# A change to a kernel

A Trainium2 kernel in Tile for eight cores. Each change is traced through the code before it is run; then its result is given, and at the end why.

## The inputs

From the reference program:

~~~python
kernel_name = 'mk_xattn_seq_d1_seqx_r4_edb9d5'
~~~

The reference program's inputs, by name, type and shape, before any split over the cores:

~~~text
x: bfloat16 [8, 256, 256]
ctx_1024: bfloat16 [8, 256, 256]
mask_BxSxS2_fk0: bfloat16 [8, 256, 256]
L0_xattn_Wq: bfloat16 [256, 256]
L0_xattn_bq: bfloat16 [256]
L0_xattn_Wk: bfloat16 [256, 256]
L0_xattn_bk: bfloat16 [256]
L0_xattn_Wv: bfloat16 [256, 256]
L0_xattn_bv: bfloat16 [256]
L0_xattn_Wo: bfloat16 [256, 256]
L0_xattn_bo: bfloat16 [256]
L0_xattn_Wg: bfloat16 [256, 256]
L0_xattn_bg: bfloat16 [256]
L0_xattn_W1: bfloat16 [1024, 256]
L0_xattn_b1: bfloat16 [1024]
L0_xattn_W2: bfloat16 [256, 1024]
L0_xattn_b2: bfloat16 [256]
L0_xattn_g1: bfloat16 [256]
L0_xattn_be1: bfloat16 [256]
L0_xattn_g2: bfloat16 [256]
L0_xattn_be2: bfloat16 [256]
~~~

## The kernel

This version passes the check below.

~~~python
from contextlib import ExitStack
import concourse.bass as bass
import concourse.tile as tile
from concourse import mybir
from concourse.masks import make_identity
from concourse.libnrt import CoreAddress, get_dma_mask_from_physical
from concourse.replica_groups import logical_to_physical_core_id
F32 = mybir.dt.float32
BF = mybir.dt.bfloat16
ACT = mybir.ActivationFunctionType
ALU = mybir.AluOpType
ENG = mybir.EngineType
PFX = "L0_xattn_"
GROUPS = [list(range(8))]
LOW, MIN_RC, MAX_RC = 1.0e-34, 1.0e-34, 1.0e33
SHIFT = -74.0
def mask_to_rank0(rank):
    return get_dma_mask_from_physical(logical_to_physical_core_id(rank, 0), logical_to_physical_core_id(0, 0))
def input_shard_spec():
    b = (("core_a", "core_b", "hbm"), None, None)
    return {"x": b, "ctx_1024": b, "mask_BxSxS2_fk0": b}
def kernel(tc, ins, outs):
    nc = tc.nc
    out = outs[0]
    W = {k: ins[PFX + k] for k in ("Wq", "bq", "Wk", "bk", "Wv", "bv", "Wo", "bo", "Wg", "bg", "W1", "b1", "W2", "b2", "g1", "be1", "g2", "be2")}
    with ExitStack() as st:
        cp = st.enter_context(tc.sbuf_pool(name="const", bufs=1))
        wk = st.enter_context(tc.sbuf_pool(name="work", bufs=2))
        pp = st.enter_context(tc.sbuf_pool(name="pexp", bufs=4))
        ps = st.enter_context(tc.psum_pool(name="ps", bufs=1))
        res = cp.tile([128, 2, 256], BF, name="res")
        with tc.manual_schedule(engines={ENG.Pool, ENG.PE, ENG.Activation, ENG.DVE}):
            last, good, redo = compute(nc, tc, ins, W, cp, wk, pp, ps, res)
        tc.hold_ready_signals(GROUPS, behind=last.ins)
        res2 = cp.tile([128, 2, 256], BF, name="res2")
        ok = nc.values_load(good[0:1, 0:1], min_val=0, max_val=1)
        with tc.If(ok < 1):
            redo(res2)
        fine = nc.values_load(good[0:1, 0:1], engines=(ENG.Pool, ENG.SP), min_val=0, max_val=1)
        with tc.If(fine < 1):
            nc.sync.dma_start(out=res[:], in_=res2[:])
        every = [cp.tile([128, 8, 256], BF, name=f"every{s}") for s in range(2)]
        n_inc = sum(bin(mask_to_rank0(r)).count("1") for r in range(1, 8))
        with tc.collective(replica_groups=GROUPS, shared_outs=[e[:] for e in every], sems=2) as cc:
            for s in range(2):
                for arm in tc.SwitchCoreId([ENG.Pool, ENG.SP], n=512):
                    rank = arm.logical % 8
                    if rank == 0:
                        if s == 0:
                            cc.wait_entry_barrier(synchronizes=[e[:] for e in every])
                        nc.sync.dma_start(out=out[0, s * 128:(s + 1) * 128, :], in_=res[:, s, :])
                        cc.wait_inc(cc.sems[s], n_inc, acquire=[every[s][:]])
                        nc.sync.dma_start(out=out[1:8, s * 128:(s + 1) * 128, :].rearrange("b p d -> p b d"), in_=every[s][:, 1:8, :])
                    else:
                        base = arm.logical - rank
                        tp = logical_to_physical_core_id(base, arm.node_id_4)
                        tgt = CoreAddress.from_physical(tp)
                        cc.remote_dma(every[s][:, rank, :], res[:, s, :], remote_sem=cc.sems[s], pid=tgt.pnc, routing_id=tgt.rid,
                                      dma_engine_mask=get_dma_mask_from_physical(arm.pa.phys, tp))
def compute(nc, tc, ins, W, cp, wk, pp, ps, res):
    V, A, P, T = nc.vector, nc.scalar, nc.gpsimd, nc.tensor
    mm = T.matmul
    x_sb = cp.tile([128, 2, 256], BF, name="x_sb")
    nc.sync.dma_start(out=x_sb[:, 0, :], in_=ins["x"][0, :128, :])
    A.dma_start(out=x_sb[:, 1, :], in_=ins["x"][0, 128:, :])
    m_sb = cp.tile([128, 2, 256], BF, name="m_sb")
    nc.sync.dma_start(out=m_sb[:], in_=ins["mask_BxSxS2_fk0"][0].rearrange("(s p) t -> p s t", p=128))
    A.preload_act_table_set("natural_log_exp_and_others")
    WT = {}
    for n, src, kk, oo in (("Wq", W["Wq"][:, :], 2, 256), ("Wk", W["Wk"][:, :], 2, 256), ("Wv", W["Wv"][:, :], 2, 256), ("Wo", W["Wo"][:, :], 2, 256),
                           ("ctx", ins["ctx_1024"][0], 2, 256), ("Wg", W["Wg"][:, :], 2, 256), ("W1", W["W1"][:, :], 2, 1024), ("W2", W["W2"][:, :], 8, 256)):
        WT[n] = cp.tile([128, kk, oo], BF, name=n + "T")
        nc.sync.dma_start_transpose(out=WT[n][:], in_=src)
    count = [0]
    def bank(i, shape, dt, name):
        count[0] += 1
        return ps.tile(shape, dt, name=f"{name}_{count[0]}", offset=2048 * i)
    z = cp.tile([128, 128], BF, name="z")
    V.memset(z[:], 0.0)
    def keep_busy(n, b=0, w=4):
        wps = bank(b, [128, w, 128], F32, "wps")
        for _ in range(n):
            mm(wps[:], lhsT=z[:], rhs=z[:, None, :].to_broadcast([128, w, 128]), start=True, stop=True)
    keep_busy(6)
    keep_busy(1, 0, 2)
    par = [cp.tile([6 - 2 * g, 128], BF, name=f"par{g}") for g in range(2)]
    bt = cp.tile([128, 1792], BF, name="bt")
    V.memset(bt[:], 0.0)
    BO = {"bv": 0, "bo": 256, "b2": 512, "b1": 768}
    rows = {"g1": (0, 0), "be1": (0, 2), "bq": (0, 4), "g2": (1, 0), "be2": (1, 2)}
    def load_par(n):
        g, r = rows[n]
        P.dma_start(out=par[g][r:r + 2, :], in_=W[n][:].rearrange("(k p) -> k p", p=128))
    def load_bias(n):
        P.dma_start(out=bt[0:1, BO[n]:BO[n] + W[n].shape[0]], in_=W[n][:].rearrange("(o d) -> o d", o=1))
    for n in ("g1", "be1", "bq"):
        load_par(n)
    ident = cp.tile([128, 128], BF, name="ident")
    iot = cp.tile([128, 8], mybir.dt.int32, name="iot")
    P.iota(iot[:], pattern=[[-16, 8]], base=0, channel_multiplier=1)
    make_identity(nc, ident[:])
    va = cp.tile([128, 2, 16, 17], BF, name="va")
    low = cp.tile([128, 16, 17], BF, name="low")
    big = cp.tile([128, 128], BF, name="big")
    pmx = [cp.tile([128, 4, 128], BF, name=f"pmx{i}") for i in range(2)]
    def pool_loads(names):
        for n in names:
            if n == "bg":
                P.dma_start(out=bt[1:2, 256:512], in_=W["bg"][:].rearrange("(o d) -> o d", o=1))
            elif n in rows:
                load_par(n)
            else:
                load_bias(n)
    def pool_constants():
        P.memset(va[:, :, :, 16:17], 1.0)
        P.memset(low[:], 0.0)
        P.memset(low[0:1, :, 16:17], LOW)
        P.tensor_copy(pmx[0][:], pm[:, 0:4, None].to_broadcast([128, 4, 128]))
        P.tensor_scalar(big[:], ident[:], 4.0e9, None, op0=ALU.mult)
    pool_loads(("bv",))
    pm = cp.tile([128, 8], F32, name="pm")
    ge = cp.tile([128, 8], F32, name="ge")
    V.tensor_scalar(ge[:], iot[:], 0, None, op0=ALU.is_ge)
    V.tensor_scalar(pm[:], iot[:], 15, None, op0=ALU.is_le)
    V.tensor_tensor(pm[:], pm[:], ge[:], op=ALU.mult)
    c_neg1e9 = cp.tile([128, 1], F32, name="c_neg1e9")
    V.memset(c_neg1e9[:], -1.0e9)
    c_eps = cp.tile([128, 1], F32, name="c_eps")
    V.memset(c_eps[:], 1e-5)
    c_mhalf = cp.tile([128, 1], F32, name="c_mhalf")
    V.memset(c_mhalf[:], -0.5)
    ones = cp.tile([128, 128], BF, name="ones")
    V.memset(ones[:], 1.0)
    A.activation(pmx[1][:], pm[:, 4:8, None].to_broadcast([128, 4, 128]), ACT.Identity)
    sel2 = cp.tile([128, 128], BF, name="sel2")
    def bias(ps, n):
        mm(ps, lhsT=sel2[:], rhs=bt[:, BO[n]:BO[n] + 256], start=True, stop=False)
    def biasT(ps, n, o, first):
        mm(ps, lhsT=bt[:, BO[n] + o:BO[n] + o + 128], rhs=sel2[:, :ps.shape[-1]], start=first, stop=False)
    mv = cp.tile([128, 2, 2], F32, name="mv1")
    st1 = cp.tile([128, 2, 6], F32, name="st1")
    rstd1 = cp.tile([128, 2, 1], F32, name="rstd1")
    def ln1_stats(s):
        V.bn_stats(st1[:, s, :], x_sb[:, s, :])
    def ln1_aggr(s):
        V.bn_aggr(mv[:, s, :], st1[:, s, :])
        A.activation(rstd1[:, s, :], mv[:, s, 1:2], ACT.Ln, bias=c_eps[:], scale=1.0)
        A.activation(rstd1[:, s, :], rstd1[:, s, :], ACT.Exp, scale=-0.5)
    mneg = cp.tile([128, 2, 256], BF, name="mneg")
    ln1_stats(0)
    V.tensor_scalar(sel2[:], iot[:, 0:1].to_broadcast([128, 128]), 1, None, op0=ALU.is_le)
    ln1_aggr(0)
    ln1_stats(1)
    ln1_aggr(1)
    V.tensor_scalar(mneg[:], m_sb[:], -1.0, None, op0=ALU.add)
    pool_loads(("bo", "bg", "g2", "be2", "b1", "b2"))
    pool_constants()
    wT = cp.tile([128, 2, 256], BF, name="wT")
    mT_ps = bank(4, [128, 2, 256], BF, "mT_ps")
    for q in range(2):
        for t in range(2):
            T.transpose(mT_ps[:, t, q * 128:(q + 1) * 128], m_sb[:, q, t * 128:(t + 1) * 128], ident[:])
    w0 = cp.tile([128, 2], BF, name="w0")
    prm = [cp.tile([128, 6 - 2 * g], F32, name=f"prm{g}") for g in range(2)]
    pps = [None, None]
    def tr_prm(g):
        n = par[g].shape[0]
        pps[g] = bank(5 - g, [128, n], BF, "pps")
        T.transpose(pps[g][:], par[g][:], ident[:n, :n])
    def make_prm(g):
        V.tensor_copy(prm[g][:], pps[g][:])
    def col(n, i):
        g, r = rows[n]
        return prm[g][:, r + i:r + i + 1]
    tr_prm(0)
    keep_busy(1, 0, 2)
    xh = cp.tile([128, 2, 256], BF, name="xh")
    psT = [[bank(6 - 4 * s + k, [128, 128], BF, "psT") for k in range(2)] for s in range(2)]
    xnT = cp.tile([128, 2, 256], BF, name="xnT")
    qT = cp.tile([128, 2, 256], BF, name="qT")
    kT = cp.tile([128, 2, 256], BF, name="kT")
    qm = cp.tile([128, 2, 16, 128], BF, name="qm")
    def ln1(s):
        V.tensor_scalar(xh[:, s, :], x_sb[:, s, :], mv[:, s, 0:1], rstd1[:, s, :], op0=ALU.subtract, op1=ALU.mult)
        for k in range(2):
            T.transpose(psT[s][k][:], xh[:, s, k * 128:(k + 1) * 128], ident[:])
    def ln1_evac(s):
        A.activation(xnT[:, 0, s * 128:(s + 1) * 128], psT[s][0][:], ACT.Identity, bias=col("be1", 0), scale=col("g1", 0))
        V.tensor_scalar(xnT[:, 1, s * 128:(s + 1) * 128], psT[s][1][:], col("g1", 1), col("be1", 1), op0=ALU.mult, op1=ALU.add)
    def proj(o, n, m, ss=slice(0, 256)):
        for k in range(2):
            mm(o, lhsT=WT[n][:, k, m * 128:(m + 1) * 128], rhs=xnT[:, k, ss], start=(k == 0), stop=(k == 1))
    ln1(0)
    A.activation(wT[:, :, 0:128], mT_ps[:, :, 0:128], ACT.Exp, bias=c_neg1e9[:], scale=1.0e9)
    make_prm(0)
    zs = bank(0, [128, 1], F32, "zs")
    xs = bank(1, [128, 2], F32, "xs")
    rz = cp.tile([128, 1], F32, name="rz")
    g1z = cp.tile([128, 2], F32, name="g1z")
    xm = cp.tile([128, 2], BF, name="xm")
    ln1(1)
    V.tensor_scalar(w0[:], wT[:, :, 0], 1.0e-6, None, op0=ALU.max)
    for t in range(2):
        mm(zs[:], lhsT=ones[:], rhs=w0[:, t:t + 1], start=(t == 0), stop=(t == 1))
    for k in range(2):
        for t in range(2):
            mm(xs[:, k:k + 1], lhsT=xh[:, t, k * 128:(k + 1) * 128], rhs=w0[:, t:t + 1], start=(t == 0), stop=(t == 1))
    ln1_evac(0)
    V.reciprocal(rz[:], zs[:])
    ln1_evac(1)
    A.activation(wT[:, :, 128:256], mT_ps[:, :, 128:256], ACT.Exp, bias=c_neg1e9[:], scale=1.0e9)
    V.tensor_scalar(g1z[:], prm[0][:, 0:2], rz[:], -1.0, op0=ALU.mult, op1=ALU.mult)
    V.tensor_tensor(g1z[:], xs[:], g1z[:], op=ALU.mult)
    V.tensor_tensor(xm[:], g1z[:], prm[0][:, 2:4], op=ALU.subtract)
    q00 = bank(0, [128, 128], F32, "q")
    q01 = bank(6, [128, 128], F32, "q")
    q1 = bank(7, [128, 256], F32, "q")
    k0 = bank(1, [128, 256], F32, "k")
    k1 = bank(4, [128, 256], F32, "k")
    km = bank(5, [128, 2], F32, "km")
    proj(q00[:], "Wq", 0, slice(0, 128))
    for h in range(0, 4, 2):
        V.scalar_tensor_tensor(qm[:, 0, h:h + 2, :], q00[:, None, :].to_broadcast([128, 2, 128]), col("bq", 0),
                               pm[:, h:h + 2, None].to_broadcast([128, 2, 128]), op0=ALU.add, op1=ALU.mult)
    proj(k0[:], "Wk", 0)
    for m2 in range(2):
        for k in range(2):
            mm(km[:, m2:m2 + 1], lhsT=WT["Wk"][:, k, m2 * 128:(m2 + 1) * 128], rhs=xm[:, k:k + 1], start=(k == 0), stop=(k == 1))
    proj(q01[:], "Wq", 0, slice(128, 256))
    proj(q1[:], "Wq", 1)
    proj(k1[:], "Wk", 1)
    vps = bank(5, [128, 2, 256], F32, "v_")
    def make_v(t):
        bias(vps[:, t, :], "bv")
        for k in range(2):
            mm(vps[:, t, :], lhsT=xnT[:, k, t * 128:(t + 1) * 128], rhs=WT["Wv"][:, k, :], start=False, stop=(k == 1))
    def make_qm(s, h, n, eng=V):
        return eng.tensor_tensor(qm[:, s, h:h + n, :], qT[:, h // 8, None, s * 128:(s + 1) * 128].to_broadcast([128, n, 128]), pmx[h % 8 // 4][:, :n, :], op=ALU.mult)
    nkm = cp.tile([128, 2], F32, name="nkm")
    A.activation(nkm[:], km[:], ACT.Identity)
    A.activation(kT[:, 0, :], k0[:], ACT.Identity, bias=nkm[:, 0:1], scale=1.0)
    A.activation(qT[:, 0, 0:128], q00[:], ACT.Identity, bias=col("bq", 0), scale=1.0)
    A.activation(qT[:, 0, 128:256], q01[:], ACT.Identity, bias=col("bq", 0), scale=1.0)
    V.tensor_scalar(qT[:, 1, :], q1[:], col("bq", 1), None, op0=ALU.add)
    scs, pvs, pw = {}, {}, {}
    ON_PE = (7,)
    def scores(c):
        s, c4 = c // 4, c % 4
        m = c4 // 2
        scs[c] = bank(2 * (c % 2), [128, 2, 512], F32, "sc")
        for t in range(2):
            o = scs[c][:, t, :].rearrange("p (h s) -> p h s", h=4)
            tt = slice(t * 128, (t + 1) * 128)
            if c == 0:
                continue
            mm(o, lhsT=kT[:, m, tt], rhs=qm[:, s, 4 * c4:4 * c4 + 4, :], start=True, stop=(c not in ON_PE))
            if c in ON_PE:
                mm(o, lhsT=mneg[:, s, tt], rhs=big[:, None, :].to_broadcast([128, 4, 128]), start=False, stop=True)
        if c == 0:
            for t in range(2):
                for h in range(0, 4, 2):
                    o = scs[c][:, t, :].rearrange("p (h s) -> p h s", h=4)
                    mm(o[:, h:h + 2, :], lhsT=kT[:, 0, t * 128:(t + 1) * 128], rhs=qm[:, 0, h:h + 2, :], start=True, stop=True)
    def expo(c):
        pw[c] = pp.tile([128, 2, 4, 128], BF, name="p")
        for ts in ((0, 2),) if c in range(1, 7) else ((0, 1), (1, 2)):
            A.activation(pw[c][:, ts[0]:ts[1]].rearrange("p t h s -> p t (h s)"), scs[c][:, ts[0]:ts[1], :], ACT.Exp, bias=SHIFT, scale=0.25)
    def mul(c):
        s = c // 4
        if c in ON_PE:
            return
        w = pp.tile([128, 2, 4, 128], BF, name="pw")
        V.tensor_tensor(w[:], pw[c][:], wT[:, :, None, s * 128:(s + 1) * 128].to_broadcast([128, 2, 4, 128]), op=ALU.mult)
        pw[c] = w
    def pv0(s):
        pvs[s] = bank(6 + s, [128, 16, 17], F32, "pv")
        mm(pvs[s][:], lhsT=sel2[:], rhs=low[:], start=True, stop=False)
    def pvm(c):
        s, c4 = c // 4, c % 4
        for j in range(4):
            h = 4 * c4 + j
            for t in range(2):
                mm(pvs[s][:, h, :], lhsT=pw[c][:, t, j, :], rhs=va[:, t, h, :], start=False, stop=(c4 == 3 and j == 3 and t == 1))
    X = [{}, {}]
    def pre(s, half):
        ss = slice(s * 128, (s + 1) * 128)
        if half == 0:
            X[s]["pr"] = bank(4 + s, [128, 256], F32, "pr")
            bias(X[s]["pr"][:], "bo")
            mm(X[s]["pr"][:], lhsT=ident[:], rhs=x_sb[:, s, :], start=False, stop=False)
        else:
            for k in range(2):
                mm(X[s]["pr"][:], lhsT=WT["ctx"][:, k, ss], rhs=WT["Wg"][:, k, :], start=False, stop=False)
    def norm(s):
        o = X[s]["o"] = wk.tile([128, 16, 16], BF, name="o")
        rc = wk.tile([128, 16, 1], F32, name="rc")
        V.reciprocal(rc[:], pvs[s][:, :, 16:17])
        X[s]["rc"] = rc
        V.tensor_tensor(o[:], pvs[s][:, :, 0:16], rc[:].to_broadcast([128, 16, 16]), op=ALU.mult)
    def oT(s):
        oT_ps = X[s]["oT_ps"] = bank(6, [128, 2, 128], BF, "oT_ps")
        of = X[s]["o"][:].rearrange("p h d -> p (h d)")
        for k in range(2):
            T.transpose(oT_ps[:, k, :], of[:, k * 128:(k + 1) * 128], ident[:])
    def oT_evac(s):
        t = X[s]["oT"] = wk.tile([128, 2, 128], BF, name="oT")
        V.tensor_copy(t[:], X[s]["oT_ps"][:])
    def wo(s):
        for k in range(2):
            mm(X[s]["pr"][:], lhsT=X[s]["oT"][:, k, :], rhs=WT["Wo"][:, k, :], start=False, stop=(k == 1))
    def stats(s):
        st6 = wk.tile([128, 6], F32, name="st6")
        V.bn_stats(st6[:], X[s]["pr"][:])
        X[s]["mv"] = wk.tile([128, 2], F32, name="mv2")
        V.bn_aggr(X[s]["mv"][:], st6[:])
    def rstd(s):
        r = X[s]["rstd"] = wk.tile([128, 1], F32, name="rstd")
        if s == 0:
            P.tensor_tensor(r[:], X[s]["mv"][:, 1:2], c_eps[:], op=ALU.add)
            P.tensor_tensor(r[:], r[:], c_mhalf[:], op=ALU.pow)
        else:
            A.activation(r[:], X[s]["mv"][:, 1:2], ACT.Ln, bias=c_eps[:], scale=1.0)
            A.activation(r[:], r[:], ACT.Exp, scale=-0.5)
    def t2(s):
        t = X[s]["t2"] = wk.tile([128, 256], F32, name="t2")
        A.activation(t[:], X[s]["pr"][:], ACT.Identity)
    def t2h(s):
        t = X[s]["t2h"] = wk.tile([128, 256], BF, name="t2h")
        for k in range(2):
            kc = slice(k * 128, (k + 1) * 128)
            V.tensor_scalar(t[:, kc], X[s]["pr"][:, kc], X[s]["mv"][:, 0:1], X[s]["rstd"][:], op0=ALU.subtract, op1=ALU.mult)
    def lT(s):
        X[s]["lT_ps"] = [bank(2 + k, [128, 128], BF, "lT")[:] for k in range(2)]
        for k in range(2):
            T.transpose(X[s]["lT_ps"][k], X[s]["t2h"][:, k * 128:(k + 1) * 128], ident[:])
    def lT_evac(s):
        l = X[s]["lT"] = [wk.tile([128, 128], BF, name=f"lTs{k}") for k in range(2)]
        A.activation(l[0][:], X[s]["lT_ps"][0], ACT.Identity, bias=col("be2", 0), scale=col("g2", 0))
        V.tensor_scalar(l[1][:], X[s]["lT_ps"][1], col("g2", 1), col("be2", 1), op0=ALU.mult, op1=ALU.add)
    def ffn1_bias(s, which=(0, 1)):
        n = X[s]["n"] = 2 if s == 0 else 4
        per = 8 // n
        h = X[s].setdefault("hp", {})
        hT = X[s].setdefault("hT", {})
        for i in which:
            b = (0, 1)[i] if s == 0 else (4, 6, 0, 1)[i]
            h[i] = bank(b, [128, per, 128], F32, "hp")[:]
            hT[i] = wk.tile([128, per, 128], BF, name=f"hT{s}_{i}")
            for j in range(per):
                biasT(h[i][:, j, :], "b1", (i * per + j) * 128, j == 0)
    def ffn1(s, i):
        n = X[s]["n"]
        for j in range(8 // n):
            f = i * 8 // n + j
            for k in range(2):
                mm(X[s]["hp"][i][:, j, :], lhsT=WT["W1"][:, k, f * 128:(f + 1) * 128], rhs=X[s]["lT"][k][:], start=False, stop=(j == 8 // n - 1 and k == 1))
    def relu(s, i, on_act):
        if on_act:
            A.activation(X[s]["hT"][i][:], X[s]["hp"][i], ACT.Relu)
        else:
            V.tensor_scalar(X[s]["hT"][i][:], X[s]["hp"][i], 0.0, None, op0=ALU.max)
    def ffn2_bias(s):
        X[s]["yo"] = bank(7 - 5 * s, [128, 256], F32, "yo")
        bias(X[s]["yo"][:], "b2")
    def ffn2(s, i, last):
        n = X[s]["n"]
        for j in range(8 // n):
            f = i * 8 // n + j
            mm(X[s]["yo"][:], lhsT=X[s]["hT"][i][:, j, :], rhs=WT["W2"][:, f, :], start=False, stop=(j == 8 // n - 1 and last))
    def final(s, res=res):
        V.tensor_tensor(res[:, s, :], X[s]["yo"][:], X[s]["t2"][:], op=ALU.add)
    off = cp.tile([128, 2, 16], BF, name="off")
    good = cp.tile([1, 1], mybir.dt.int32, name="good")
    def check(s):
        r = X[s]["rc"][:].rearrange("p h o -> p (h o)")
        c = wk.tile([128, 16], F32, name="clamped")
        P.tensor_scalar(c[:], r, MIN_RC, MAX_RC, op0=ALU.max, op1=ALU.min)
        P.tensor_tensor(off[:, s, :], c[:], r, op=ALU.subtract)
    def verdict():
        n = bank(7, [1, 32], F32, "n")
        mm(n[:], lhsT=ones[:, 0:1], rhs=off[:].rearrange("p s h -> p (s h)"), start=True, stop=True)
        tot = wk.tile([1, 1], F32, name="tot")
        V.tensor_reduce(tot[:], n[:], axis=mybir.AxisListType.X, op=ALU.add)
        V.tensor_scalar(good[:], tot[:], 0.0, None, op0=ALU.is_equal)
    def redo(res2):
        bk = wk.tile([2, 128], BF, name="bk")
        nc.sync.dma_start(out=bk[:], in_=W["bk"][:].rearrange("(k p) -> k p", p=128))
        bps = bank(0, [128, 2], BF, "bps")
        T.transpose(bps[:], bk[:], ident[:2, :2])
        bkc = wk.tile([128, 2], F32, name="bkc")
        V.tensor_copy(bkc[:], bps[:])
        kf = wk.tile([128, 2, 256], BF, name="kf")
        for m in range(2):
            k_ = bank(1 + m, [128, 256], F32, "kf")
            for k in range(2):
                mm(k_[:], lhsT=WT["Wk"][:, k, m * 128:(m + 1) * 128], rhs=xnT[:, k, :], start=(k == 0), stop=(k == 1))
            V.tensor_scalar(kf[:, m, :], k_[:], bkc[:, m:m + 1], None, op0=ALU.add)
        for s in range(2):
            pvs[s] = bank(7, [128, 16, 17], F32, "pv")
            for c in range(4):
                sc = bank(2 * (c % 2), [128, 4, 256], F32, "scx")
                for j in range(4):
                    h = 4 * c + j
                    mm(sc[:, j, :], lhsT=qm[:, s, h, :], rhs=kf[:, h // 8, :], start=(j % 2 == 0), stop=False)
                for j in range(4):
                    mm(sc[:, j, :], lhsT=big[:], rhs=mneg[:, s, :], start=False, stop=(j % 2 == 1))
                nmax = wk.tile([128, 4], F32, name="nmax")
                V.tensor_reduce(nmax[:], sc[:], axis=mybir.AxisListType.X, op=ALU.max)
                V.tensor_scalar(nmax[:], nmax[:], -0.25, None, op0=ALU.mult)
                p = wk.tile([128, 4, 256], BF, name="pf")
                pT_ps = bank(4 + c % 2, [128, 2, 4, 128], BF, "pT")
                for j in range(4):
                    A.activation(p[:, j, :], sc[:, j, :], ACT.Exp, bias=nmax[:, j:j + 1], scale=0.25)
                    for t in range(2):
                        T.transpose(pT_ps[:, t, j, :], p[:, j, t * 128:(t + 1) * 128], ident[:])
                pw[0] = wk.tile([128, 2, 4, 128], BF, name="pTs")
                V.tensor_copy(pw[0][:], pT_ps[:])
                for j in range(4):
                    h = 4 * c + j
                    for t in range(2):
                        mm(pvs[s][:, h, :], lhsT=pw[0][:, t, j, :], rhs=va[:, t, h, :], start=(h == 0 and t == 0), stop=(h == 15 and t == 1))
            rest(s, res2)
    def rest(s, res2):
        X[s] = {}
        norm(s)
        pre(s, 0)
        pre(s, 1)
        oT(s)
        oT_evac(s)
        wo(s)
        stats(s)
        rstd(s)
        t2(s)
        t2h(s)
        lT(s)
        lT_evac(s)
        n = 2 if s == 0 else 4
        ffn1_bias(s, range(n))
        for i in range(n):
            ffn1(s, i)
            relu(s, i, True)
        ffn2_bias(s)
        for i in range(n):
            ffn2(s, i, i == n - 1)
        final(s, res2)
    scores(0)
    expo(0)
    make_qm(0, 4, 4)
    for h in range(0, 16, 4):
        last = make_qm(1, h, 4, P)
    V.tensor_scalar(kT[:, 1, :], k1[:], nkm[:, 1:2], None, op0=ALU.add)
    scores(1)
    expo(1)
    make_v(0)
    tr_prm(1)
    make_v(1)
    make_qm(0, 8, 4)
    make_qm(0, 12, 4)
    make_prm(1)
    V.tensor_copy(va[:, :, :, 0:16], vps[:].rearrange("p t (h d) -> p t h d", d=16))
    scores(2)
    expo(2)
    mul(0)
    pre(0, 0)
    pv0(0)
    scores(3)
    expo(3)
    pre(0, 1)
    pvm(0)
    mul(1)
    scores(4)
    expo(4)
    pre(1, 0)
    pvm(1)
    mul(2)
    scores(5)
    expo(5)
    pvm(2)
    mul(3)
    pvm(3)
    norm(0)
    check(0)
    scores(6)
    expo(6)
    pv0(1)
    mul(4)
    scores(7)
    expo(7)
    oT(0)
    pvm(4)
    mul(5)
    oT_evac(0)
    mul(6)
    wo(0)
    pvm(5)
    stats(0)
    rstd(0)
    pvm(6)
    pvm(7)
    t2h(0)
    norm(1)
    check(1)
    t2(0)
    pre(1, 1)
    ffn1_bias(0)
    keep_busy(1, 3)
    lT(0)
    oT(1)
    oT_evac(1)
    lT_evac(0)
    wo(1)
    stats(1)
    rstd(1)
    verdict()
    ffn1(0, 0)
    ffn1(0, 1)
    ffn1_bias(1, (0, 1))
    relu(0, 0, True)
    relu(0, 1, True)
    t2h(1)
    ffn2_bias(0)
    ffn2(0, 0, False)
    ffn2(0, 1, True)
    lT(1)
    lT_evac(1)
    t2(1)
    ffn1_bias(1, (2, 3))
    final(0)
    for i in range(4):
        ffn1(1, i)
        relu(1, i, i % 2 == 1)
        if i == 0:
            ffn2_bias(1)
    for i in range(4):
        ffn2(1, i, i == 3)
    final(1)
    return last, good, redo
~~~

## The check

Each version is built for the chip and then run in the instruction-level simulator with its race detector on. The run must end, and the outputs must be finite and agree with the reference within bounds. A version can fail by a data race, a semaphore race, a deadlock, NaN or inf, wrong values, a read of memory that it has not written, or a refusal by the build. The simulator fills memory that was never written with NaN and refuses most reads of bytes that still belong to an earlier tile. Tile gives a tile its slot at its first write; tiles of one tag take their slots in the order in which the code first writes them, while other ready work may be reordered; a deadlock over slots is found when the kernel is built.

## Change 1, to the kernel above

~~~diff
--- before.py
+++ after.py
@@ -77,12 +77,13 @@
         return ps.tile(shape, dt, name=f"{name}_{count[0]}", offset=2048 * i)
     z = cp.tile([128, 128], BF, name="z")
     V.memset(z[:], 0.0)
-    def keep_busy(n, b=0, w=4):
-        wps = bank(b, [128, w, 128], F32, "wps")
-        for _ in range(n):
-            mm(wps[:], lhsT=z[:], rhs=z[:, None, :].to_broadcast([128, w, 128]), start=True, stop=True)
-    keep_busy(6)
-    keep_busy(1, 0, 2)
+    def keep_busy(*widths, b=0):
+        wps = bank(b, [128, 4, 128], F32, "wps")
+        for w in widths:
+            mm(wps[:, :w, :], lhsT=z[:], rhs=z[:, None, :].to_broadcast([128, w, 128]), start=True, stop=True)
+    keep_busy(4, 4, 4, 4, 4, 4, 2)
+    iot = cp.tile([128, 8], mybir.dt.int32, name="iot")
+    P.iota(iot[:], pattern=[[-16, 8]], base=0, channel_multiplier=1)
     par = [cp.tile([6 - 2 * g, 128], BF, name=f"par{g}") for g in range(2)]
     bt = cp.tile([128, 1792], BF, name="bt")
     V.memset(bt[:], 0.0)
@@ -96,8 +97,6 @@
     for n in ("g1", "be1", "bq"):
         load_par(n)
     ident = cp.tile([128, 128], BF, name="ident")
-    iot = cp.tile([128, 8], mybir.dt.int32, name="iot")
-    P.iota(iot[:], pattern=[[-16, 8]], base=0, channel_multiplier=1)
     make_identity(nc, ident[:])
     va = cp.tile([128, 2, 16, 17], BF, name="va")
     low = cp.tile([128, 16, 17], BF, name="low")
@@ -172,8 +171,8 @@
     def col(n, i):
         g, r = rows[n]
         return prm[g][:, r + i:r + i + 1]
+    keep_busy(2)
     tr_prm(0)
-    keep_busy(1, 0, 2)
     xh = cp.tile([128, 2, 256], BF, name="xh")
     psT = [[bank(6 - 4 * s + k, [128, 128], BF, "psT") for k in range(2)] for s in range(2)]
     xnT = cp.tile([128, 2, 256], BF, name="xnT")
@@ -192,13 +191,13 @@
             mm(o, lhsT=WT[n][:, k, m * 128:(m + 1) * 128], rhs=xnT[:, k, ss], start=(k == 0), stop=(k == 1))
     ln1(0)
     A.activation(wT[:, :, 0:128], mT_ps[:, :, 0:128], ACT.Exp, bias=c_neg1e9[:], scale=1.0e9)
-    make_prm(0)
     zs = bank(0, [128, 1], F32, "zs")
     xs = bank(1, [128, 2], F32, "xs")
     rz = cp.tile([128, 1], F32, name="rz")
-    g1z = cp.tile([128, 2], F32, name="g1z")
+    xg = cp.tile([128, 2], F32, name="xg")
     xm = cp.tile([128, 2], BF, name="xm")
     ln1(1)
+    make_prm(0)
     V.tensor_scalar(w0[:], wT[:, :, 0], 1.0e-6, None, op0=ALU.max)
     for t in range(2):
         mm(zs[:], lhsT=ones[:], rhs=w0[:, t:t + 1], start=(t == 0), stop=(t == 1))
@@ -209,9 +208,8 @@
     V.reciprocal(rz[:], zs[:])
     ln1_evac(1)
     A.activation(wT[:, :, 128:256], mT_ps[:, :, 128:256], ACT.Exp, bias=c_neg1e9[:], scale=1.0e9)
-    V.tensor_scalar(g1z[:], prm[0][:, 0:2], rz[:], -1.0, op0=ALU.mult, op1=ALU.mult)
-    V.tensor_tensor(g1z[:], xs[:], g1z[:], op=ALU.mult)
-    V.tensor_tensor(xm[:], g1z[:], prm[0][:, 2:4], op=ALU.subtract)
+    V.scalar_tensor_tensor(xg[:], xs[:], rz[:], prm[0][:, 0:2], op0=ALU.mult, op1=ALU.mult)
+    V.tensor_tensor(xm[:], xg[:], prm[0][:, 2:4], op=ALU.add)
     q00 = bank(0, [128, 128], F32, "q")
     q01 = bank(6, [128, 128], F32, "q")
     q1 = bank(7, [128, 256], F32, "q")
@@ -237,7 +235,7 @@
     def make_qm(s, h, n, eng=V):
         return eng.tensor_tensor(qm[:, s, h:h + n, :], qT[:, h // 8, None, s * 128:(s + 1) * 128].to_broadcast([128, n, 128]), pmx[h % 8 // 4][:, :n, :], op=ALU.mult)
     nkm = cp.tile([128, 2], F32, name="nkm")
-    A.activation(nkm[:], km[:], ACT.Identity)
+    A.activation(nkm[:], km[:], ACT.Identity, scale=-1.0)
     A.activation(kT[:, 0, :], k0[:], ACT.Identity, bias=nkm[:, 0:1], scale=1.0)
     A.activation(qT[:, 0, 0:128], q00[:], ACT.Identity, bias=col("bq", 0), scale=1.0)
     A.activation(qT[:, 0, 128:256], q01[:], ACT.Identity, bias=col("bq", 0), scale=1.0)
@@ -247,9 +245,14 @@
     def scores(c):
         s, c4 = c // 4, c % 4
         m = c4 // 2
-        scs[c] = bank(2 * (c % 2), [128, 2, 512], F32, "sc")
+        b = 2 * (c % 2)
+        if c in (0, 7):
+            scs[c] = [bank(b + t, [128, 512], F32, "sc")[:] for t in range(2)]
+        else:
+            sc = bank(b, [128, 2, 512], F32, "sc")
+            scs[c] = [sc[:, t, :] for t in range(2)] + [sc]
         for t in range(2):
-            o = scs[c][:, t, :].rearrange("p (h s) -> p h s", h=4)
+            o = scs[c][t].rearrange("p (h s) -> p h s", h=4)
             tt = slice(t * 128, (t + 1) * 128)
             if c == 0:
                 continue
@@ -259,12 +262,15 @@
         if c == 0:
             for t in range(2):
                 for h in range(0, 4, 2):
-                    o = scs[c][:, t, :].rearrange("p (h s) -> p h s", h=4)
+                    o = scs[c][t].rearrange("p (h s) -> p h s", h=4)
                     mm(o[:, h:h + 2, :], lhsT=kT[:, 0, t * 128:(t + 1) * 128], rhs=qm[:, 0, h:h + 2, :], start=True, stop=True)
     def expo(c):
         pw[c] = pp.tile([128, 2, 4, 128], BF, name="p")
-        for ts in ((0, 2),) if c in range(1, 7) else ((0, 1), (1, 2)):
-            A.activation(pw[c][:, ts[0]:ts[1]].rearrange("p t h s -> p t (h s)"), scs[c][:, ts[0]:ts[1], :], ACT.Exp, bias=SHIFT, scale=0.25)
+        if c in (0, 7):
+            for t in range(2):
+                A.activation(pw[c][:, t].rearrange("p h s -> p (h s)"), scs[c][t], ACT.Exp, bias=SHIFT, scale=0.25)
+        else:
+            A.activation(pw[c][:].rearrange("p t h s -> p t (h s)"), scs[c][2][:], ACT.Exp, bias=SHIFT, scale=0.25)
     def mul(c):
         s = c // 4
         if c in ON_PE:
@@ -497,13 +503,13 @@
     rstd(0)
     pvm(6)
     pvm(7)
-    t2h(0)
     norm(1)
     check(1)
+    t2h(0)
     t2(0)
     pre(1, 1)
     ffn1_bias(0)
-    keep_busy(1, 3)
+    keep_busy(4, b=3)
     lT(0)
     oT(1)
     oT_evac(1)
~~~

### Trace

1. The diff, in order.
 - `keep_busy` now takes widths, uses one `[128, 4, 128]` F32 tile per call and writes `wps[:, :w, :]`. The two opening calls merge into one on bank 0, seven matmuls.
 - `iot` and its `P.iota` move ahead of `par`, `bt` and the Pool loads.
 - `keep_busy(2)` goes before `tr_prm(0)` instead of after it (banks 0 and 5).
 - `make_prm(0)` goes after `ln1(1)`.
 - `g1z` becomes `xg`; three Vector instructions become a reciprocal followed by two, and `xm` loses its minus sign.
 - `nkm` gains `scale=-1.0`.
 - `scores` gives c = 0 and 7 two one-bank tiles (banks 0, 1 and 2, 3); other c keep a two-bank tile, stored as a list of three. `expo` indexes accordingly.
 - `t2h(0)` goes after `norm(1)` and `check(1)`; the later warm-up is `keep_busy(4, b=3)`.

2. Warm-up. The tile is 4·128·4 = 2048 bytes, one bank. First trip: w = 4, N = 512. Last trip of the opening call: w = 2, N = 256, in the first 1024 bytes. Operand shapes agree: `z[:, None, :].to_broadcast([128, w, 128])` against `wps[:, :w, :]`. Does anything read the unwritten half after `keep_busy(2)`? No line reads `wps`. The next bank 0 tile is `zs`, written with `start=True` on t = 0. The call `keep_busy(4, b=3)` binds b by keyword, and no positional use remains. Closed.

3. The `iot` move. `iot` is allocated on the line before `P.iota`, and its Vector readers (`ge`, `pm`, `sel2`) come later. Is Pool held up? `P.iota` needs no input, and `make_identity` still precedes every use of `ident`. `pool_constants()` reads `pm` only after Vector has been given its writes. Nothing reads the old position.

4. `make_prm(0)`. It reads `pps[0]` (bank 5), written by `tr_prm(0)`. Who reads `prm[0]` between the old and new places? Between them are allocations and `ln1(1)`, which uses `x_sb`, `mv`, `rstd1` and `ident`. The first `col(...)` is in `ln1_evac(0)`, afterwards. Vector is now: xh(0), xh(1), copy of prm, w0. On PE, `ln1(1)`'s transposes go to banks 2 and 3 and need no prm. Bank 5 is taken next by `km`, whose matmuls wait for the copy; the copy needs no later PE work. No circle.

5. The algebra. Before: g1z = −g1·rz, then −xs·g1·rz, then xm = −(xs·g1·rz) − be1. Now xg = (xs·rz)·g1 and xm = xg + be1, exactly the opposite sign. Does the sign get back before it is used? `km` is linear in `xm`, so `km` flips. `nkm` is now `Identity` with scale −1.0, giving −km, equal to the old value apart from rounding order. Readers of `nkm`: the bias of `kT[:, 0, :]` and the add into `kT[:, 1, :]`; both want the negative. `redo` uses neither `xm` nor `nkm`. The weight `w0` is at least 1e-6, so zs is at least about 2.56e-4 and rz is finite.

6. Legality of the new instruction. `V.scalar_tensor_tensor(xg[:], xs[:], rz[:], prm[0][:, 0:2], ...)` follows the argument order of the `qm` one: tensor, scalar, tensor. `xs` is PSUM, `prm` is SBUF, `rz` is an fp32 `[128, 1]`, and `xg` is fp32 SBUF. The Trainium skill's PSUM page allows at most one PSUM tensor input; there is one. `xs` is complete: k = 0 finishes its two matmuls before k = 1 starts, and the second start clears bits, not data. Column 0 therefore survives. `k0` takes bank 1 after this read; Vector reaches it without needing `k0`.

7. Scores c = 0. Banks 0 and 1 now have separate tiles. t = 0 writes bank 0 in two halves (h = 0, 2), each N = 256; t = 1 writes bank 1. Bank 0's former tile is `q00`, last read by the `qT[:, 0, 0:128]` activation; bank 1's is `k0`, last read by `kT[:, 0, :]`. Both activations precede `expo(0)` on ScalarE, and need only PE work issued before `scores(0)`: `q00`, `k0`, `km`. Could the second half's `start=True` spoil the first half? It clears bits only, and nothing accumulates on the first half afterwards.

8. Scores c = 1 to 6. c = 3: banks 2 and 3, `scs[3][t]` is `sc[:, t, :]`, and `.rearrange("p (h s) -> p h s", h=4)` gives `[128, 4, 128]`. `expo` reads `scs[c][2][:]`, `[128, 2, 512]`, into `[128, 2, 512]`. c = 2 takes banks 0 and 1 after both c = 0 tiles are released by the two activations of `expo(0)`, issued earlier.

9. Scores c = 7. Two tiles replace c = 5's two-bank tile, both waiting for `expo(5)`, already issued. Per bank: `start=True, stop=False`, then the mask matmul with `stop=True`. `expo(7)` writes `pw[7][:, t]` (`[128, 4, 128]`, flattened to 512) from `[128, 512]`, for t = 0, 1; all of `pw[7]` is filled before `pvm(7)`. `mul(7)` returns at once, and `pvm` reads that same tile. Bank 3 then goes to `keep_busy`, then `lT(0)`; both follow `expo(7)`.

10. The `t2h(0)` move. Can Vector block in `norm(1)` while PE waits for `t2h(0)`? `norm(1)` needs `pvm(7)` on PE; before that PE has `wo(0)`, `pvm(5)` and `pvm(6)`, whose Vector inputs (`oT_evac(0)`, `mul(5)`, `mul(6)`) were issued earlier. PE first needs `t2h(0)` at `lT(0)`, after `pvm(7)`. Tags: `o` and `rc` have two slots and two uses so far, `clamped` likewise. `check(1)` on Pool sits behind `rstd(0)` and waits for `rc(1)`, which Vector gives without Pool. `t2h(0)` needs `rstd(0)`, earlier on Pool. Bank 4 keeps its readers in the order `t2h(0)`, `t2(0)`, and is next taken by `ffn1_bias(1, (0, 1))`, after both. No circle.

11. Weighing. The riskiest places are the sign flip of `xm` and the split bank ownership at c = 0 and 7. The first is closed by `scale=-1.0` on `nkm`; the second by the per-bank activations in `expo` and the in-order release of `q00`, `k0` and c = 5. No unwritten byte, cycle or illegal operand was found. The forecast is that the version passes.

Verdict before the run: it passes the check (chance of passing: 93 in 100).

### Result

The version passed the check.

## Why change 1 passed

A near version deadlocked:

~~~text
concourse.bass_interp.DeadlockException: Deadlock detected!
Tile wps_36_485 (needed by I-486, InstMatmult from kernel.py::83) is waiting for a slot of tag 'offset=0 bytes=2048 bufs=1 align_bytes=32' of pool 'ps' (bufs=1); all of that tag's slots are held by hp_34_473.
If the tiles on a line above must be live at the same time, raise bufs= for their tag or give some of them another tag.
If tiles on the same bytes must be live at the same time, give one of them other bytes, for example with offset= or a larger ring window.
Core 0, ins I-487, InstMatmult from kernel.py::83 deadlocked waiting for instruction I-486, InstMatmult from kernel.py::83 to start in instruction I-487
[cut]
~~~

From that version to this one:

~~~diff
--- before.py
+++ after.py
@@ -510,5 +510,5 @@
     pre(1, 1)
     ffn1_bias(0)
-    keep_busy(1, 3)
+    keep_busy(4, b=3)
     lT(0)
     oT(1)
~~~

The place most likely to break is the late warm-up call. `def keep_busy(*widths, b=0)` takes every positional value as a width, so the bank can only be given by keyword.

In the near version `keep_busy(1, 3)` meant widths 1 and 3 on bank 0: two matmuls, fitting the two instructions I-486 and I-487 in the message. Bank 0 was then owned by the first tile of `ffn1_bias(0)`, whose banks are `(0, 1)[i]`. The message says so: `wps_36_485` needs offset 0, held by `hp_34_473`. That tile is freed only after `relu(0, 0, True)`, which needs `ffn1(0, 0)`, issued on the same in-order PE queue behind the warm-up. The wait closes on itself. The rule is from the message and the code: one slot (`bufs=1`) per offset.

With `keep_busy(4, b=3)` the tile takes bank 3. Its last owner is the second score tile of c = 7, read by `expo(7)`, which was issued earlier and whose PE inputs (`scores(7)`) precede the warm-up. `lT(0)` takes bank 3 afterwards. The other two calls are on bank 0 by intent, before `zs` claims it.

On a chip. No chip run of this version is shown, and a pass in the simulator leaves that open.

The trace in hindsight. Step 2 decided it: "binds b by keyword, and no positional use remains" as a bank, and step 9 places bank 3 between `expo(7)` and `lT(0)`. The trace did not work out that bank 0 is held by `hp` at that point, and its last step ranked the sign flip and the score tiles as riskier.

Two false steps. Step 1 says that three Vector instructions "become a reciprocal followed by two"; `V.reciprocal(rz[:], zs[:])` was there before the change, so the three become two and the reciprocal stays. Step 9: "`mul(7)` returns at once". The schedule calls `mul(0)` to `mul(6)` and no `mul(7)`; `pw[7]` stays the `expo(7)` tile anyway.

The pass settles, for the simulator, the split score tiles and the later `t2h(0)`. It does not by itself settle the sign of `xm` against `scale=-1.0`: `nkm` adds one vector to every key, which shifts all of a query's scores in a head alike and cancels when `norm` divides, and a sum out of range goes to `redo`. The sign rests on the algebra of step 5.

To carry over. When a helper's positional parameters become a star-argument list, recheck every call for a value that used to be a bank number, and check who holds the default bank at that point in the PE order.
